# A change to a kernel

A Trainium2 kernel in Tile. Each change is traced through the code before it is run; then its result is given, and at the end why.

## The inputs

From the reference program:

~~~python
kernel_name = 'mk_prb_d1_jaxref_r4_0970cb'
_drawn_inputs = setup_inputs
def setup_inputs(seed: int=0):
    np.random.seed(seed)
    _w = jnp.asarray
    def _L0_attn_setup():
        import jax, jax.numpy as jnp
        import numpy as np
        B, L, D = (2, 512, 256)
        H, HD = (16, 64)
        LD = 64
        key = jax.random.key(seed)
        ks = jax.random.split(key, 6)
        s = lambda fan_in: 1.0 / np.sqrt(fan_in)
        x_bld = jax.random.normal(ks[0], (B, L, D), dtype=jnp.float32)
        Wq = jax.random.normal(ks[1], (D, H, HD), dtype=jnp.float32) * s(D)
        Wkv_down = jax.random.normal(ks[2], (D, LD), dtype=jnp.float32) * s(D)
        Wk_up = jax.random.normal(ks[3], (LD, H, HD), dtype=jnp.float32) * s(LD)
        Wv_up = jax.random.normal(ks[4], (LD, H, HD), dtype=jnp.float32) * s(LD)
        Wout = jax.random.normal(ks[5], (H, HD, D), dtype=jnp.float32) * s(H * HD)
        return {'x_bld': x_bld, 'Wq': Wq, 'Wkv_down': Wkv_down, 'Wk_up': Wk_up, 'Wv_up': Wv_up, 'Wout': Wout}
    _L0_attn_in = _L0_attn_setup()
    def _L0_ffn_setup():
        import jax, jax.numpy as jnp
        import numpy as np
        D_MODEL = 256
        key = jax.random.key(seed)
        k_x, k_w, k_a1, k_a2 = jax.random.split(key, 4)
        x = jax.random.normal(k_x, (4, 512, D_MODEL), dtype=jnp.float32)
        weight = jax.random.normal(k_w, (D_MODEL, D_MODEL), dtype=jnp.float32) * 0.02
        aux_weight1 = jax.random.normal(k_a1, (D_MODEL, D_MODEL), dtype=jnp.float32) * 0.02
        aux_weight2 = jax.random.normal(k_a2, (D_MODEL, D_MODEL), dtype=jnp.float32) * 0.02
        bias = jnp.zeros((D_MODEL,), dtype=jnp.float32)
        return {'x': x, 'weight': weight, 'aux_weight1': aux_weight1, 'aux_weight2': aux_weight2, 'bias': bias}
    _L0_ffn_in = _L0_ffn_setup()
    _d = {'L0_attn_x_bld': _L0_attn_in['x_bld'], 'L0_attn_Wq': _L0_attn_in['Wq'], 'L0_attn_Wkv_down': _L0_attn_in['Wkv_down'], 'L0_attn_Wk_up': _L0_attn_in['Wk_up'], 'L0_attn_Wv_up': _L0_attn_in['Wv_up'], 'L0_attn_Wout': _L0_attn_in['Wout'], 'L0_ffn_weight': _L0_ffn_in['weight'], 'L0_ffn_aux_weight1': _L0_ffn_in['aux_weight1'], 'L0_ffn_aux_weight2': _L0_ffn_in['aux_weight2'], 'L0_ffn_bias': _L0_ffn_in['bias']}
    _x0 = _d['L0_attn_x_bld']
    _d['L0_attn_x_bld'] = jax.random.normal(jax.random.fold_in(jax.random.key(seed), 1), (8, 1024, 256), dtype=_x0.dtype)
    del _x0
    return _d
def setup_inputs(seed=0):
    import zlib
    import numpy as np
    out = dict(_drawn_inputs(seed))
    spreads = {'L0_ffn_bias': (0.0, 0.1)}
    factors = {}
    for name, (base, spread) in spreads.items():
        noise = np.random.default_rng([zlib.crc32(name.encode()), seed]).standard_normal(out[name].shape)
        drawn = base * np.exp(spread * noise) if base else spread * noise
        out[name] = jnp.asarray(drawn.astype(out[name].dtype))
    for name, factor in factors.items():
        out[name] = (out[name] * factor).astype(out[name].dtype)
    return out
~~~

## The kernel

This version passes the check below.

~~~python
import math
from contextlib import ExitStack
import concourse.bass as bass
import concourse.tile as tile
from concourse import mybir
from concourse.masks import make_identity
from concourse._compat import with_exitstack
F32 = mybir.dt.float32
FR = mybir.dt.float32r
F16 = mybir.dt.float16
BF = mybir.dt.bfloat16
I32 = mybir.dt.int32
AF = mybir.ActivationFunctionType
ALU = mybir.AluOpType
AX = mybir.AxisListType
PSUM = bass.MemoryType.PSUM
EPS = 1e-5
POOL_LO = (2, 6)
LO_MOD = 9
XB = 2
PB = 4
HB = 7
YB = 4
LEAD_Q = 2.5
LEAD_M = 1.4
LAG_HI = 0
LAG_LO = 0
LAG_PV = 3
LAG_PV0 = 3
GROUP = 1
FIN = 0.12
POST_BY = 0.6
PREP_FROM = 0.05
PREP_BY = 0.65
SHIFT = 4.0 * math.log(2.0)
@with_exitstack
def kernel_body(
    ctx: ExitStack,
    tc: tile.TileContext,
    x: bass.AP,
    wq: bass.AP,
    wdown: bass.AP,
    wkup: bass.AP,
    wvup: bass.AP,
    wout: bass.AP,
    fw: bass.AP,
    fa1: bass.AP,
    fa2: bass.AP,
    fbias: bass.AP,
    out: bass.AP,
):
    nc = tc.nc
    B, L, D = x.shape
    H = wq.shape[1]
    NP = H // 2
    NB = L // 128
    NT = L // 512
    assert D == 256 and wq.shape[2] == 64 and wdown.shape[1] == 64
    const = ctx.enter_context(tc.tile_pool(name="const", bufs=1))
    ident = const.tile([128, 128], F32, name="ident")
    make_identity(nc, ident)
    mask = const.tile([128, 512], BF, name="mask")
    nc.gpsimd.memset(mask, 0.0)
    nc.gpsimd.affine_select(
        out=mask[:, 384:512],
        in_=mask[:, 384:512],
        pattern=[[-1, 128]],
        compare_op=ALU.is_ge,
        fill=-3.0e38,
        base=0,
        channel_multiplier=1,
    )
    junk = const.tile([128, 512], BF, name="junk")
    shift = const.tile([128, 1], F32, name="shift")
    nc.gpsimd.memset(shift, SHIFT)
    GH = const.tile([128, 2, NP, 128], FR, name="GH")
    GL = const.tile([128, 2, NP, 128], FR, name="GL")
    VOH = const.tile([128, NP, 256], FR, name="VOH")
    VOL = const.tile([128, NP, 256], FR, name="VOL")
    WDH = const.tile([128, 2, 128], FR, name="WDH")
    WDL = const.tile([128, 2, 128], FR, name="WDL")
    W3H = const.tile([128, 2, 256], FR, name="W3H")
    W3L = const.tile([128, 2, 256], FR, name="W3L")
    BI = const.tile([2, 256], FR, name="BI")
    ON2 = const.tile([2, 128], FR, name="ON2")
    def dma(dst, src):
        nc.sync.dma_start(dst.bitcast(F32), src.bitcast(F32))
    def split(hi, lo, src):
        nc.scalar.copy(hi, src)
        nc.vector.tensor_tensor(lo, src, hi.bitcast(F32), ALU.subtract)
    with tc.tile_pool(name="wst", bufs=1) as ws, tc.tile_pool(
        name="wrot", bufs=2
    ) as wr, tc.tile_pool(name="wps", bufs=4, space=PSUM) as wp:
        wd = ws.tile([128, 2, 64], F32, name="wd")
        nc.sync.dma_start(wd, wdown.rearrange("(a p) c -> p a c", p=128))
        wqs = ws.tile([128, 2, H * 64], F32, name="wqs")
        nc.sync.dma_start(wqs, wq.rearrange("(a p) h k -> p a (h k)", p=128))
        wks = ws.tile([64, H * 64], F32, name="wks")
        nc.scalar.dma_start(wks, wkup.rearrange("c h k -> c (h k)"))
        wvs = ws.tile([64, H * 64], F32, name="wvs")
        nc.scalar.dma_start(wvs, wvup.rearrange("c h k -> c (h k)"))
        wos = ws.tile([128, NP, 256], F32, name="wos")
        nc.sync.dma_start(wos, wout.rearrange("(p h) k o -> (h k) p o", h=2))
        fws = ws.tile([128, 2, 256], F32, name="fws")
        nc.scalar.dma_start(fws, fw.rearrange("(a p) d -> p a d", p=128))
        a1s = ws.tile([128, 2, 256], F32, name="a1s")
        nc.scalar.dma_start(a1s, fa1.rearrange("(a p) d -> p a d", p=128))
        a2s = ws.tile([128, 2, 256], F32, name="a2s")
        nc.scalar.dma_start(a2s, fa2.rearrange("(a p) d -> p a d", p=128))
        bs = ws.tile([1, 256], F32, name="bs")
        nc.sync.dma_start(bs, fbias.rearrange("(a d) -> a d", a=1))
        pt = wp.tile([64, 256], F32, tag="wp", name="pt")
        for a in range(2):
            nc.tensor.transpose(pt[:, a * 128 : (a + 1) * 128], wd[:, a, :], ident)
        wdt = ws.tile([64, 256], F32, name="wdt")
        nc.scalar.copy(wdt, pt)
        wabs = ws.tile([64, 256], F32, name="wabs")
        nc.scalar.activation(wabs, wdt, AF.Abs)
        mx = ws.tile([64, 1], F32, name="mx")
        nc.vector.tensor_reduce(mx, wabs, AX.X, ALU.max)
        nc.vector.tensor_scalar(mx, mx, 2.0 ** -60, 2.0 ** 60, ALU.max, ALU.min)
        sg = ws.tile([64, 1], F32, name="sg")
        nc.vector.tensor_scalar(
            sg.bitcast(I32), mx.bitcast(I32), 0x7F800000, None, ALU.bitwise_and
        )
        rs = ws.tile([64, 1], F32, name="rs")
        nc.vector.tensor_scalar(
            rs.bitcast(I32), sg.bitcast(I32), -1, 254 << 23, ALU.mult, ALU.add
        )
        sk = ws.tile([64, 1], F32, name="sk")
        nc.vector.tensor_scalar(sk, sg, 0.125, None, ALU.mult)
        wdd = ws.tile([64, 256], F32, name="wdd")
        nc.vector.tensor_scalar(wdd, wdt, rs, None, ALU.mult)
        pd = wp.tile([128, 2, 64], F32, tag="wp", name="pd")
        for a in range(2):
            nc.tensor.transpose(
                pd[:, a, :], wdd[:, a * 128 : (a + 1) * 128], ident[:64, :64]
            )
        for r in range(2):
            split(WDH[:, :, r * 64 : r * 64 + 64], WDL[:, :, r * 64 : r * 64 + 64], pd)
        wksc = ws.tile([64, H * 64], F32, name="wksc")
        nc.vector.tensor_scalar(wksc, wks, sk, None, ALU.mult)
        wvsc = ws.tile([64, H * 64], F32, name="wvsc")
        nc.vector.tensor_scalar(wvsc, wvs, sg, None, ALU.mult)
        bdk = [ws.tile([128, 128], F32, name=f"bdk{i}") for i in range(2)]
        bdv = [ws.tile([128, 128], F32, name=f"bdv{i}") for i in range(2)]
        for t in bdk + bdv:
            nc.gpsimd.memset(t, 0.0)
        for p in range(NP):
            cs = slice(p * 128, (p + 1) * 128)
            pq = wp.tile([128, 256], F32, tag="wp", name="pq")
            for a in range(2):
                nc.tensor.transpose(pq[:, a * 128 : (a + 1) * 128], wqs[:, a, cs], ident)
            wqt = wr.tile([128, 256], F32, name="wqt")
            nc.scalar.copy(wqt, pq)
            pk = wp.tile([128, 128], F32, tag="wp", name="pk")
            nc.tensor.transpose(pk[:, 0:64], wksc[:, cs], ident[:64, :64])
            nc.tensor.transpose(pk[:, 64:128], wvsc[:, cs], ident[:64, :64])
            bk, bv = bdk[p % 2], bdv[p % 2]
            for r in range(2):
                rr = slice(r * 64, r * 64 + 64)
                nc.vector.tensor_copy(bk[rr, rr], pk[rr, 0:64])
                nc.vector.tensor_copy(bv[rr, rr], pk[rr, 64:128])
            pg = wp.tile([128, 2, 128], F32, tag="wp", name="pg")
            for a in range(2):
                nc.tensor.matmul(
                    pg[:, a, :], wqt[:, a * 128 : (a + 1) * 128], bk, start=True, stop=True
                )
            split(GH[:, :, p, :], GL[:, :, p, :], pg)
            pv = wp.tile([128, 256], F32, tag="wp", name="pv")
            nc.tensor.matmul(pv, bv, wos[:, p, :], start=True, stop=True)
            split(VOH[:, p, :], VOL[:, p, :], pv)
        wtt = ws.tile([128, 2, 256], F32, name="wtt")
        t1 = ws.tile([128, 2, 256], F32, name="t1")
        for a in range(2):
            pw = wp.tile([128, 256], F32, tag="wp", name="pw")
            for c in range(2):
                nc.tensor.transpose(
                    pw[:, c * 128 : (c + 1) * 128], fws[:, c, a * 128 : (a + 1) * 128], ident
                )
            nc.scalar.copy(wtt[:, a, :], pw)
        for e in range(2):
            p1 = wp.tile([128, 256], F32, tag="wp", name="p1")
            for a in range(2):
                nc.tensor.matmul(
                    p1,
                    a1s[:, a, e * 128 : (e + 1) * 128],
                    wtt[:, a, :],
                    start=(a == 0),
                    stop=(a == 1),
                )
            nc.scalar.copy(t1[:, e, :], p1)
        for c in range(2):
            p3 = wp.tile([128, 256], F32, tag="wp", name="p3")
            for e in range(2):
                nc.tensor.matmul(
                    p3,
                    t1[:, e, c * 128 : (c + 1) * 128],
                    a2s[:, e, :],
                    start=(e == 0),
                    stop=(e == 1),
                )
            split(W3H[:, c, :], W3L[:, c, :], p3)
        bhl = ws.tile([1, 256], FR, name="bhl")
        blo = ws.tile([1, 256], FR, name="blo")
        split(bhl, blo, bs)
        dma(BI[0:1, :], bhl)
        dma(BI[1:2, :], blo)
        nc.gpsimd.memset(ON2.bitcast(F32), 1.0)
    xp = ctx.enter_context(tc.tile_pool(name="xp", bufs=2))
    hp = ctx.enter_context(tc.tile_pool(name="hp", bufs=2))
    sp = ctx.enter_context(tc.tile_pool(name="sp", bufs=4))
    pp = ctx.enter_context(tc.tile_pool(name="pp", bufs=4))
    ps_s = ctx.enter_context(tc.tile_pool(name="ps_s", bufs=3, space=PSUM))
    ps_m = ctx.enter_context(tc.tile_pool(name="ps_m", bufs=2, space=PSUM))
    ps_a = ctx.enter_context(tc.tile_pool(name="ps_a", bufs=1, space=PSUM))
    ps_x = ctx.enter_context(tc.tile_pool(name="ps_x", bufs=2, space=PSUM))
    xb, xn_s, CK1, CK2, VV, XH, XL = {}, {}, {}, {}, {}, {}, {}
    HT, XT, YT, Y, MX = {}, {}, {}, {}, {}
    cnt = {"lo": 0}
    def stats(b):
        t = xp.tile([128, NB, 256], F32, tag="x", name="xb")
        xb[b] = t
        for h in range(2):
            nh = NB // 2
            nc.sync.dma_start(
                t[:, h * nh : (h + 1) * nh, :],
                x[b, h * nh * 128 : (h + 1) * nh * 128, :].rearrange(
                    "(n p) d -> p n d", p=128
                ),
            )
        for _ in range(4):
            yield
        st = sp.tile([128, NB, 6], F32, tag="bst", name="st", bufs=2)
        mv = sp.tile([128, NB, 2], F32, tag="mv", name="mv", bufs=2)
        for i in range(NB):
            nc.vector.bn_stats(st[:, i, :], t[:, i, :])
            yield
        for i in range(NB):
            nc.vector.bn_aggr(mv[:, i, :], st[:, i, :])
        yield
        v = sp.tile([128, NB], F32, tag="v", name="v", bufs=2)
        r = sp.tile([128, NB], F32, tag="r", name="r", bufs=2)
        w = sp.tile([128, NB], F32, tag="w", name="w", bufs=2)
        xn_s[b] = (mv, r)
        nc.vector.tensor_scalar(v, mv[:, :, 1], EPS, None, ALU.add)
        yield
        nc.vector.tensor_scalar(
            r.bitcast(I32), v.bitcast(I32), 1, None, ALU.arith_shift_right
        )
        yield
        nc.vector.tensor_scalar(
            r.bitcast(I32), r.bitcast(I32), -1, 0x5F3759DF, ALU.mult, ALU.add
        )
        nc.vector.tensor_scalar(v, v, -0.5, None, ALU.mult)
        yield
        for _ in range(3):
            nc.vector.tensor_tensor(w, r, r, ALU.mult)
            yield
            nc.vector.tensor_tensor(w, w, v, ALU.mult)
            yield
            nc.vector.scalar_tensor_tensor(r, w, 1.5, r, ALU.add, ALU.mult)
            yield
    NSTAT = 4 + NB + 1 + 3 + 9
    def normalize(b, T, g):
        mv, r = xn_s[b]
        xns = []
        for k in range(2):
            i = T * 4 + g * 2 + k
            xn = sp.tile([128, 256], F32, tag="xn", name="xn", bufs=4)
            nc.vector.tensor_scalar(
                xn, xb[b][:, i, :], mv[:, i, 0:1], r[:, i : i + 1], ALU.subtract, ALU.mult
            )
            xns.append(xn)
        return xns
    def prep_x(b, T, g, xns):
        if g == 0:
            XH[b, T] = hp.tile([128, 2, 512], FR, tag="xH", name="xH")
            XL[b, T] = hp.tile([128, 2, 512], FR, tag="xL", name="xL")
        xH, xL = XH[b, T], XL[b, T]
        ps = ps_x.tile([128, 2, 256], F32, tag="px", name="psx")
        for k, xn in enumerate(xns):
            for a in range(2):
                nc.tensor.transpose(
                    ps[:, a, k * 128 : (k + 1) * 128], xn[:, a * 128 : (a + 1) * 128], ident
                )
        cs = slice(g * 256, (g + 1) * 256)
        split(xH[:, :, cs], xL[:, :, cs], ps)
    def prep_c(b, T):
        if T == 0:
            CK1[b] = xp.tile([128, L], FR, tag="ck1", name="ck1")
            CK2[b] = xp.tile([65, L], FR, tag="ck2", name="ck2")
            VV[b] = xp.tile([128, NB, 130], F16, tag="vv", name="vv")
            nc.gpsimd.memset(CK2[b][64:65, :].bitcast(F32), 1.0)
            nc.gpsimd.memset(VV[b][:, :, 128:130], 1.0)
        ck1, ck2, vv = CK1[b], CK2[b], VV[b]
        xH, xL = XH[b, T], XL[b, T]
        cs = slice(T * 512, (T + 1) * 512)
        ps = ps_x.tile([128, 512], F32, tag="px", name="psc")
        n = 0
        for w_, x_ in ((WDH, xH), (WDH, xL), (WDL, xH)):
            for a in range(2):
                nc.tensor.matmul(ps, w_[:, a, :], x_[:, a, :], start=(n == 0), stop=(n == 5))
                n += 1
        nc.scalar.copy(ck2[0:64, cs], ps[0:64, :])
        nc.scalar.copy(ck1[64:128, cs], ps[64:128, :])
        nc.vector.tensor_tensor(
            ck1[0:64, cs], ps[0:64, :], ck2[0:64, cs].bitcast(F32), ALU.subtract
        )
        c32 = sp.tile([64, 512], F32, tag="c32", name="c32", bufs=1)
        nc.scalar.copy(c32, ps[0:64, :])
        yield
        pv = ps_x.tile([128, 4, 64], F32, tag="px", name="psv")
        for j in range(4):
            nc.tensor.transpose(
                pv[:, j, :], c32[:, j * 128 : (j + 1) * 128], ident[:64, :64]
            )
        js = slice(T * 4, T * 4 + 4)
        nc.scalar.copy(vv[:, js, 64:128], pv)
        nc.vector.tensor_tensor(vv[:, js, 0:64], pv, vv[:, js, 64:128], ALU.subtract)
    def ffn(b, T, ii):
        xH, xL = XH[b, T], XL[b, T]
        cs = slice(ii * 128, (ii + 1) * 128)
        ps = ps_x.tile([128, 256], F32, tag="px", name="psf")
        n = 0
        for x_, w_ in ((xH, W3H), (xL, W3H), (xH, W3L)):
            for a in range(2):
                nc.tensor.matmul(ps, x_[:, a, cs], w_[:, a, :], start=(n == 0), stop=False)
                n += 1
        nc.tensor.matmul(ps, ON2, BI, start=False, stop=True)
        th = sp.tile([128, 256], F32, tag="th", name="th", bufs=2)
        nc.scalar.activation(th, ps, AF.Tanh)
        xs = xb[b][:, T * 4 + ii, :]
        nc.gpsimd.tensor_tensor(xs, xs, th, ALU.add)
    def proj_q(b, T, p):
        xH, xL = XH[b, T], XL[b, T]
        ps = ps_x.tile([128, 512], F32, tag="px", name="psq")
        n = 0
        for w_, x_ in ((GH, xH), (GH, xL), (GL, xH)):
            for a in range(2):
                nc.tensor.matmul(
                    ps, w_[:, a, p, :], x_[:, a, :], start=(n == 0), stop=(n == 5)
                )
                n += 1
        qh = hp.tile([128, 512], FR, tag="qh", name="qh", bufs=3)
        ql = hp.tile([128, 512], FR, tag="ql", name="ql", bufs=3)
        split(qh, ql, ps)
        HT[b, T, p] = (qh, ql)
        yield
    def max_pass(b, T, p):
        qh, ql = HT[b, T, p]
        for h in range(2):
            rr = slice(h * 64, h * 64 + 64)
            xt = hp.tile([128, 512], FR, tag=f"xt{h}", name=f"xt{h}", bufs=XB)
            yt = hp.tile([65, 512], FR, tag=f"yt{h}", name=f"yt{h}", bufs=XB)
            XT[b, T, p, h] = xt
            YT[b, T, p, h] = yt
            dma(xt[0:64, :], qh[rr, :])
            dma(xt[64:128, :], qh[rr, :])
            dma(yt[0:64, :], ql[rr, :])
        Mx = sp.tile([128, 2, 4], F32, tag="mx", name="Mx", bufs=3)
        cks = (CK2[b], CK1[b])
        m0 = {}
        for ii in range(4):
            for c in range(T + 1):
                for h in range(2):
                    rr = slice(h * 64, h * 64 + 64)
                    st = qh[rr, ii * 128 : (ii + 1) * 128]
                    n = 512 if c < T else (ii + 1) * 128
                    pm = ps_m.tile([128, 512], F32, tag="pm", name="pm")
                    nc.tensor.matmul(
                        pm[:, :n], st, cks[h][rr, c * 512 : c * 512 + n], start=True, stop=True
                    )
                    if c < T:
                        m0[h] = sp.tile([128, 1], F32, tag="m0", name="m0", bufs=8)
                        nc.vector.tensor_reduce(m0[h], pm, AX.X, ALU.max)
                    else:
                        nc.vector.tensor_tensor_reduce(
                            out=junk[:, :n],
                            in0=pm[:, :n],
                            in1=mask[:, 512 - n : 512],
                            scale=1.0,
                            scalar=m0[h] if T else -3.0e38,
                            op0=ALU.add,
                            op1=ALU.max,
                            accum_out=Mx[:, h, ii : ii + 1],
                        )
                    yield
        MX[b, T, p] = Mx
    def max_finish(b, T, p):
        Mx = MX[b, T, p]
        pt = ps_x.tile([8, 128], F32, tag="px", name="psm")
        nc.tensor.transpose(pt, Mx.rearrange("p h i -> p (h i)"), ident)
        mt = sp.tile([8, 128], FR, tag="mt", name="mt", bufs=2)
        nc.scalar.activation(mt, pt, AF.Identity, bias=shift[0:8, :], scale=-1.0)
        for h in range(2):
            dma(
                YT[b, T, p, h][64:65, :].rearrange("o (i q) -> o i q", i=4),
                mt[h * 4 : h * 4 + 4, :],
            )
    def banks(T):
        j0 = 4 * T
        A, Bk = [], []
        for h, lst in ((0, A), (1, Bk)):
            for j in range(j0):
                lst.append([(h, j, 0, 512, False)])
            lst.append([(h, j0, 0, 512, True)])
            lst.append([(h, j0 + 1, 128, 384, True), (h, j0 + 3, 384, 128, True)])
        mid = [[(0, j0 + 2, 256, 256, True), (1, j0 + 2, 256, 256, True)]]
        return A + mid + Bk
    def diag_view(P, s):
        if s == 256:
            return P.rearrange("p (a c) -> p a c", a=2)[:, :, 0:128]
        return P.rearrange("p (a c) -> p a c", c=128)[:, 0:4:3, :]
    class Bank:
        pass
    def scores(unit, pieces):
        b, T, p = unit
        ck1, ck2 = CK1[b], CK2[b]
        k = Bank()
        k.unit, k.pieces = unit, pieces
        ps = ps_s.tile([128, 512], F32, tag="ps", name="pss")
        off = 0
        k.diag = []
        for (h, j, q0, n, dg) in pieces:
            ks = slice(j * 128, (j + 1) * 128)
            nc.tensor.matmul(
                ps[:, off : off + n],
                ck1[:, ks],
                XT[b, T, p, h][:, q0 : q0 + n],
                start=True,
                stop=False,
            )
            nc.tensor.matmul(
                ps[:, off : off + n],
                ck2[:, ks],
                YT[b, T, p, h][:, q0 : q0 + n],
                start=False,
                stop=True,
            )
            if dg:
                k.diag.append(off)
            off += n
        P = pp.tile([128, 512], F32, tag="P", name="P", bufs=PB)
        k.P = P
        nc.scalar.activation(P, ps, AF.Exp)
        if k.diag:
            if len(k.diag) == 1:
                v, pat = P[:, 0:128], [[1, 128]]
            else:
                v, pat = diag_view(P, k.diag[1]), [[0, 2], [1, 128]]
            nc.gpsimd.affine_select(
                out=v,
                in_=v,
                pattern=pat,
                compare_op=ALU.is_ge,
                fill=0.0,
                base=0,
                channel_multiplier=-1,
            )
        return k
    def cast_hi(k):
        k.hi = pp.tile([128, 512], F16, tag="hi", name="hi", bufs=HB)
        nc.scalar.copy(k.hi, k.P)
    def cast_lo(k):
        k.lo = pp.tile([128, 512], F16, tag="lo", name="lo", bufs=HB)
        cnt["lo"] += 1
        eng = nc.gpsimd if cnt["lo"] % LO_MOD in POOL_LO else nc.vector
        eng.tensor_tensor(k.lo, k.P, k.hi, ALU.subtract)
    accs = {}
    def weighted(k, head):
        b, T, p = k.unit
        vv = VV[b]
        off = 0
        for (h, j, q0, n, dg) in k.pieces:
            if h == head:
                if (k.unit, h) not in accs:
                    accs[k.unit, h] = [
                        ps_a.tile([128, 4, 66], F32, tag="acc", name="acc"),
                        [0] * 4,
                        0,
                    ]
                rec = accs[k.unit, h]
                acc = rec[0]
                for ii in range(q0 // 128, q0 // 128 + n // 128):
                    o = off + ii * 128 - q0
                    hi, lo = k.hi[:, o : o + 128], k.lo[:, o : o + 128]
                    f = sum(rec[1]) == 0
                    l = sum(rec[1]) == 16 * T + 9
                    nc.tensor.matmul(
                        acc[:, ii, 0:65], hi, vv[:, j, 64:129], start=f, stop=False
                    )
                    nc.tensor.matmul(
                        acc[:, ii, 0:64], hi, vv[:, j, 0:64], start=False, stop=False
                    )
                    nc.tensor.matmul(
                        acc[:, ii, 0:65], lo, vv[:, j, 64:129], start=False, stop=l
                    )
                    rec[1][ii] += 1
                    rec[2] += l
                if rec[2]:
                    if (b, T) not in Y:
                        Y[b, T] = [
                            hp.tile([128, 2, H, 65], F32, tag="y", name="y", bufs=YB)
                            for _ in range(2)
                        ]
                    for g in range(2):
                        nc.scalar.copy(
                            Y[b, T][g][:, :, 2 * p + h, :], acc[:, 2 * g : 2 * g + 2, 0:65]
                        )
                    del accs[k.unit, h]
                    cnt[b, T] = cnt.get((b, T), 0) + 1
            off += n
    def rescale(b, T, ii):
        yu = Y[b, T][ii // 2][:, ii % 2, :, :]
        rl = sp.tile([128, H, 1], F32, tag="rl", name="rl", bufs=2)
        nc.vector.reciprocal(rl, yu[:, :, 64:65])
        y = hp.tile([128, H * 64], F32, tag="yn", name="yn", bufs=1)
        nc.gpsimd.tensor_tensor(
            y.rearrange("p (h c) -> p h c", c=64),
            yu[:, :, 0:64],
            rl.to_broadcast([128, H, 64]),
            ALU.mult,
        )
        return y
    def posts(hidx):
        b, T = halves[hidx]
        y = rescale(b, T, 0)
        yield
        yield
        for ii in range(4):
            yH = hp.tile([128, NP, 128], FR, tag="yH", name="yH", bufs=1)
            yL = hp.tile([128, NP, 128], FR, tag="yL", name="yL", bufs=1)
            for g in range(0, NP, 4):
                n = min(4, NP - g)
                ps = ps_x.tile([128, 4, 128], F32, tag="px", name="psy")
                for k in range(n):
                    nc.tensor.transpose(
                        ps[:, k, :], y[:, (g + k) * 128 : (g + k + 1) * 128], ident
                    )
                split(yH[:, g : g + n, :], yL[:, g : g + n, :], ps[:, :n, :])
                yield
            if ii < 3:
                y = rescale(b, T, ii + 1)
            po = ps_x.tile([128, 256], F32, tag="px", name="pso")
            n = 0
            for p in range(NP):
                for y_, w_ in ((yH, VOH), (yL, VOH), (yH, VOL)):
                    nc.tensor.matmul(
                        po, y_[:, p, :], w_[:, p, :], start=(n == 0), stop=(n == 3 * NP - 1)
                    )
                    n += 1
                if p % 2 and p < NP - 1:
                    yield
            i = T * 4 + ii
            o = sp.tile([128, 256], F32, tag="o", name="o", bufs=2)
            nc.vector.tensor_tensor(o, po, xb[b][:, i, :], ALU.add)
            nc.sync.dma_start(out[b, i * 128 : (i + 1) * 128, :], o)
            yield
    units = [(b, T, p) for b in range(B) for T in range(NT) for p in range(NP)]
    halves = [(b, T) for b in range(B) for T in range(NT)]
    NU = len(units)
    def prep(hidx):
        b, T = halves[hidx]
        if T == 0:
            yield from stats(b)
        xs = []
        for g in range(2):
            xs.append(normalize(b, T, g))
            yield
        for g in range(2):
            prep_x(b, T, g, xs[g])
            yield
        yield from prep_c(b, T)
        yield
        for ii in range(4):
            ffn(b, T, ii)
            yield
    class Stream:
        def __init__(self, make, total, npieces, need=None):
            self.need = need
            self.make, self.total, self.npieces = make, total, npieces
            self.u, self.k, self.g = 0, 0, None
        def pos(self):
            return self.u + (self.k / self.npieces(self.u) if self.u < self.total else 0)
        def to(self, target):
            while self.u < self.total and self.pos() < target - 1e-9:
                if self.g is None:
                    if self.need:
                        self.need(self.u)
                    self.g = self.make(self.u)
                try:
                    next(self.g)
                    self.k += 1
                except StopIteration:
                    self.g = None
                    self.u += 1
                    self.k = 0
    def nmax(u):
        return 8 if units[u][1] == 0 else 16
    NPREP = lambda i: 10 + (NSTAT if halves[i][1] == 0 else 0)
    NPOST = 2 + 4 * ((NP + 3) // 4 + NP // 2)
    sprep = Stream(prep, len(halves), NPREP)
    sq = Stream(lambda u: proj_q(*units[u]), NU, lambda u: 1, lambda u: sprep.to(u // NP + 1))
    sm = Stream(lambda u: max_pass(*units[u]), NU, nmax, lambda u: sq.to(u + 1))
    spost = Stream(posts, len(halves), lambda i: NPOST)
    with tc.manual_schedule():
        sprep.to(1)
        sq.to(LEAD_Q)
        sm.to(LEAD_M)
        fifo_hi, fifo_lo, fifo_pv = [], [], []
        fin = [0]
        def finish(n):
            while fin[0] < min(n, NU):
                max_finish(*units[fin[0]])
                fin[0] += 1
        def advance(n_hi, n_lo, n_pv):
            while len(fifo_hi) > n_hi:
                k = fifo_hi.pop(0)
                cast_hi(k)
                fifo_lo.append(k)
            while len(fifo_lo) > n_lo:
                k = fifo_lo.pop(0)
                cast_lo(k)
                for h in sorted({q[0] for q in k.pieces}):
                    fifo_pv.append((k, h))
            while len(fifo_pv) > n_pv:
                weighted(*fifo_pv.pop(0))
        nb = 0
        for u in range(NU):
            hidx, p = divmod(u, NP)
            bk = banks(units[u][1])
            sm.to(u + 1)
            finish(u + 1)
            for s, pieces in enumerate(bk):
                k = scores(units[u], pieces)
                f = (s + 1) / len(bk)
                sm.to(u + f + LEAD_M)
                advance(LAG_HI, LAG_LO, 999)
                fifo_hi.append(k)
                finish(int(sm.pos() - FIN))
                sq.to(u + f + LEAD_Q)
                hf = (p + f) / NP
                if hidx and cnt.get(halves[hidx - 1], 0) == H:
                    spost.to(hidx - 1 + min(1.0, hf / POST_BY))
                if hidx + 1 < len(halves):
                    sprep.to(hidx + 1 + min(1.0, max(0.0, hf - PREP_FROM) / (PREP_BY - PREP_FROM)))
                nb += 1
                if nb % GROUP == 0:
                    advance(999, 999, LAG_PV0 if units[u][1] == 0 else LAG_PV)
        advance(0, 0, 0)
        spost.to(len(halves))
_INS = [
    "L0_attn_x_bld",
    "L0_attn_Wq",
    "L0_attn_Wkv_down",
    "L0_attn_Wk_up",
    "L0_attn_Wv_up",
    "L0_attn_Wout",
    "L0_ffn_weight",
    "L0_ffn_aux_weight1",
    "L0_ffn_aux_weight2",
    "L0_ffn_bias",
]
_OUTS = [((8, 1024, 256), "float32")]
def kernel(**inputs):
    import numpy as _np
    import concourse.bacc as _bacc
    import concourse.tile as _tile
    from concourse import mybir as _mybir
    from concourse.bass_utils import run_bass_kernel_spmd as _run
    nc = _bacc.Bacc("TRN2", target_bir_lowering=False, num_devices=1)
    arrays, args = {}, []
    for name in _INS:
        a = _np.ascontiguousarray(inputs[name])
        arrays[f"in_{name}_dram"] = a
        args.append(
            nc.dram_tensor(
                f"in_{name}_dram", a.shape, _mybir.dt.from_np(a.dtype), kind="ExternalInput"
            ).ap()
        )
    for i, (shape, dtype) in enumerate(_OUTS):
        dt = _mybir.dt.from_np(_np.dtype(dtype))
        args.append(nc.dram_tensor(f"out_{i}_dram", shape, dt, kind="ExternalOutput").ap())
    with _tile.TileContext(nc) as tc:
        kernel_body(tc, *args)
    r = _run(nc, [arrays], core_ids=[0])
    got = tuple(r.results[0][f"out_{i}_dram"] for i in range(len(_OUTS)))
    return got[0]
~~~

## The check

Each version is built for the chip and then run in the instruction-level simulator with its race detector on. The run must end, and the outputs must be finite and agree with the reference within bounds. A version can fail by a data race, a semaphore race, a deadlock, NaN or inf, wrong values, a read of memory that it has not written, or a refusal by the build. The simulator fills memory that was never written with NaN and refuses most reads of bytes that still belong to an earlier tile. Tile gives a tile its slot at its first write; tiles of one tag take their slots in the order in which the code first writes them, while other ready work may be reordered; a deadlock over slots is found when the kernel is built. The race detector takes semaphore waits and drains, with what follows from them, as order. Queue order serves between TensorE's matmuls and transposes, except in the row-tile case below; on another engine it does not order a compute instruction's write after an earlier compute instruction's read, whatever the distance. It also counts as data races, when nothing orders them, two engines on one PSUM bank and 32-partition quadrant, reads included; two matmuls from different row tiles of one tiling mode into one bank and quadrant; and two Pool instructions in which different Q7 cores both read or both write the same 16 partitions, the cores being counted from each operand's start partition. A wait on an engine's compute instruction covers its earlier compute instructions. Most reads of SBUF or PSUM bytes last written under another tensor's name are refused, padding included.

## Change 1, to the kernel above

~~~diff
--- before.py
+++ after.py
@@ -15,21 +15,22 @@
 AX = mybir.AxisListType
 PSUM = bass.MemoryType.PSUM
 EPS = 1e-5
-POOL_LO = (2, 6)
-LO_MOD = 9
+POOL_LO = 4
+LO_MOD = 10
+SB = 2
+MB = 3
 XB = 2
-PB = 4
-HB = 7
+PB = 3
+HB = 4
 YB = 4
 LEAD_Q = 2.5
 LEAD_M = 1.4
 LAG_HI = 0
 LAG_LO = 0
-LAG_PV = 3
-LAG_PV0 = 3
-GROUP = 1
+LAG_PV = 0
+LAG_PV0 = 0
 FIN = 0.12
-POST_BY = 0.6
+POST_BY = 0.95
 PREP_FROM = 0.05
 PREP_BY = 0.65
 SHIFT = 4.0 * math.log(2.0)
@@ -83,8 +84,8 @@
     W3L = const.tile([128, 2, 256], FR, name="W3L")
     BI = const.tile([2, 256], FR, name="BI")
     ON2 = const.tile([2, 128], FR, name="ON2")
-    def dma(dst, src):
-        nc.sync.dma_start(dst.bitcast(F32), src.bitcast(F32))
+    def dma(dst, src, eng=None):
+        (eng or nc.sync).dma_start(dst.bitcast(F32), src.bitcast(F32))
     def split(hi, lo, src):
         nc.scalar.copy(hi, src)
         nc.vector.tensor_tensor(lo, src, hi.bitcast(F32), ALU.subtract)
@@ -211,12 +212,12 @@
     hp = ctx.enter_context(tc.tile_pool(name="hp", bufs=2))
     sp = ctx.enter_context(tc.tile_pool(name="sp", bufs=4))
     pp = ctx.enter_context(tc.tile_pool(name="pp", bufs=4))
-    ps_s = ctx.enter_context(tc.tile_pool(name="ps_s", bufs=3, space=PSUM))
-    ps_m = ctx.enter_context(tc.tile_pool(name="ps_m", bufs=2, space=PSUM))
+    ps_s = ctx.enter_context(tc.tile_pool(name="ps_s", bufs=SB, space=PSUM))
+    ps_m = ctx.enter_context(tc.tile_pool(name="ps_m", bufs=MB, space=PSUM))
     ps_a = ctx.enter_context(tc.tile_pool(name="ps_a", bufs=1, space=PSUM))
     ps_x = ctx.enter_context(tc.tile_pool(name="ps_x", bufs=2, space=PSUM))
     xb, xn_s, CK1, CK2, VV, XH, XL = {}, {}, {}, {}, {}, {}, {}
-    HT, XT, YT, Y, MX = {}, {}, {}, {}, {}
+    HT, XT, YT, Y, MX, RL = {}, {}, {}, {}, {}, {}
     cnt = {"lo": 0}
     def stats(b):
         t = xp.tile([128, NB, 256], F32, tag="x", name="xb")
@@ -310,6 +311,8 @@
         c32 = sp.tile([64, 512], F32, tag="c32", name="c32", bufs=1)
         nc.scalar.copy(c32, ps[0:64, :])
         yield
+        yield
+        yield
         pv = ps_x.tile([128, 4, 64], F32, tag="px", name="psv")
         for j in range(4):
             nc.tensor.transpose(
@@ -347,17 +350,19 @@
         split(qh, ql, ps)
         HT[b, T, p] = (qh, ql)
         yield
+    def assemble(b, T, p):
+        qh, ql = HT[b, T, p]
+        xt = hp.tile([128, 2, 512], FR, tag="xt", name="xt", bufs=XB)
+        yt = hp.tile([65, 2, 512], FR, tag="yt", name="yt", bufs=XB)
+        XT[b, T, p] = xt
+        YT[b, T, p] = yt
+        for h in range(2):
+            rr = slice(h * 64, h * 64 + 64)
+            dma(xt[0:64, h, :], qh[rr, :])
+            dma(xt[64:128, h, :], qh[rr, :])
+            dma(yt[0:64, h, :], ql[rr, :])
     def max_pass(b, T, p):
         qh, ql = HT[b, T, p]
-        for h in range(2):
-            rr = slice(h * 64, h * 64 + 64)
-            xt = hp.tile([128, 512], FR, tag=f"xt{h}", name=f"xt{h}", bufs=XB)
-            yt = hp.tile([65, 512], FR, tag=f"yt{h}", name=f"yt{h}", bufs=XB)
-            XT[b, T, p, h] = xt
-            YT[b, T, p, h] = yt
-            dma(xt[0:64, :], qh[rr, :])
-            dma(xt[64:128, :], qh[rr, :])
-            dma(yt[0:64, :], ql[rr, :])
         Mx = sp.tile([128, 2, 4], F32, tag="mx", name="Mx", bufs=3)
         cks = (CK2[b], CK1[b])
         m0 = {}
@@ -385,7 +390,7 @@
                             op1=ALU.max,
                             accum_out=Mx[:, h, ii : ii + 1],
                         )
-                    yield
+                    yield 70 + n
         MX[b, T, p] = Mx
     def max_finish(b, T, p):
         Mx = MX[b, T, p]
@@ -395,139 +400,131 @@
         nc.scalar.activation(mt, pt, AF.Identity, bias=shift[0:8, :], scale=-1.0)
         for h in range(2):
             dma(
-                YT[b, T, p, h][64:65, :].rearrange("o (i q) -> o i q", i=4),
+                YT[b, T, p][64:65, h, :].rearrange("o (i q) -> o i q", i=4),
                 mt[h * 4 : h * 4 + 4, :],
             )
     def banks(T):
         j0 = 4 * T
-        A, Bk = [], []
-        for h, lst in ((0, A), (1, Bk)):
-            for j in range(j0):
-                lst.append([(h, j, 0, 512, False)])
-            lst.append([(h, j0, 0, 512, True)])
-            lst.append([(h, j0 + 1, 128, 384, True), (h, j0 + 3, 384, 128, True)])
-        mid = [[(0, j0 + 2, 256, 256, True), (1, j0 + 2, 256, 256, True)]]
-        return A + mid + Bk
-    def diag_view(P, s):
-        if s == 256:
-            return P.rearrange("p (a c) -> p a c", a=2)[:, :, 0:128]
-        return P.rearrange("p (a c) -> p a c", c=128)[:, 0:4:3, :]
+        full = lambda h, j: ([((h,), j, 0, 512)], ())
+        A = [full(0, j) for j in range(j0)] + [([((0,), j0, 0, 512)], (0,))]
+        Bk = [full(1, j) for j in range(j0)] + [([((1,), j0, 0, 512)], (0,))]
+        mid = [
+            ([((0, 1), j0 + 1, 128, 256)], (0, 256)),
+            ([((0, 1), j0 + 1, 384, 128), ((0, 1), j0 + 3, 384, 128)], (256, 384)),
+            ([((0, 1), j0 + 2, 256, 256)], (0, 256)),
+        ]
+        seq = A + mid + Bk
+        return [seq[i : i + 2] for i in range(0, len(seq), 2)]
     class Bank:
         pass
-    def scores(unit, pieces):
+    def scores(unit, group):
         b, T, p = unit
         ck1, ck2 = CK1[b], CK2[b]
+        xt, yt = XT[b, T, p], YT[b, T, p]
         k = Bank()
-        k.unit, k.pieces = unit, pieces
-        ps = ps_s.tile([128, 512], F32, tag="ps", name="pss")
-        off = 0
-        k.diag = []
-        for (h, j, q0, n, dg) in pieces:
-            ks = slice(j * 128, (j + 1) * 128)
-            nc.tensor.matmul(
-                ps[:, off : off + n],
-                ck1[:, ks],
-                XT[b, T, p, h][:, q0 : q0 + n],
-                start=True,
-                stop=False,
+        k.unit, k.width = unit, 512 * len(group)
+        k.blocks = []
+        k.P = pp.tile([128, 1024], F32, tag="P", name="P", bufs=PB)
+        for g, (prods, diag) in enumerate(group):
+            ps = ps_s.tile([128, 512], F32, tag="ps", name="pss")
+            off = 0
+            for hs, j, q0, n in prods:
+                ks = slice(j * 128, (j + 1) * 128)
+                m = n * len(hs)
+                if len(hs) == 1:
+                    xv, yv = xt[:, hs[0], q0 : q0 + n], yt[:, hs[0], q0 : q0 + n]
+                    dst = ps[:, off : off + n]
+                else:
+                    xv, yv = xt[:, :, q0 : q0 + n], yt[:, :, q0 : q0 + n]
+                    dst = ps[:, off : off + m].rearrange("p (h n) -> p h n", h=2)
+                nc.tensor.matmul(dst, ck1[:, ks], xv, start=True, stop=False)
+                nc.tensor.matmul(dst, ck2[:, ks], yv, start=False, stop=True)
+                for i, h in enumerate(hs):
+                    for c in range(0, n, 128):
+                        k.blocks.append((h, j, (q0 + c) // 128, g * 512 + off + i * n + c))
+                off += m
+            P = k.P[:, g * 512 : (g + 1) * 512]
+            nc.scalar.activation(P, ps, AF.Exp)
+            if diag:
+                if len(diag) == 1:
+                    v, pat = P[:, 0:128], [[1, 128]]
+                elif diag[1] - diag[0] == 256:
+                    v = P.rearrange("p (a c) -> p a c", a=2)[:, :, 0:128]
+                    pat = [[0, 2], [1, 128]]
+                else:
+                    v = P[:, 256:512].rearrange("p (a c) -> p a c", a=2)
+                    pat = [[0, 2], [1, 128]]
+                nc.gpsimd.affine_select(
+                    out=v,
+                    in_=v,
+                    pattern=pat,
+                    compare_op=ALU.is_ge,
+                    fill=0.0,
+                    base=0,
+                    channel_multiplier=-1,
+                )
+            yield k
+        return
+    def cast_hi(k):
+        k.hi = pp.tile([128, 1024], F16, tag="hi", name="hi", bufs=HB)
+        nc.scalar.copy(k.hi[:, : k.width], k.P[:, : k.width])
+    def cast_lo(k):
+        k.lo = pp.tile([128, 1024], F16, tag="lo", name="lo", bufs=HB)
+        for o in range(0, k.width, 512):
+            cnt["lo"] += 1
+        pool = cnt["lo"] % LO_MOD < POOL_LO if k.width > 512 else False
+        if pool:
+            nc.gpsimd.tensor_tensor(
+                k.lo[:, 512:1024], k.P[:, 512:1024], k.hi[:, 512:1024], ALU.subtract
             )
-            nc.tensor.matmul(
-                ps[:, off : off + n],
-                ck2[:, ks],
-                YT[b, T, p, h][:, q0 : q0 + n],
-                start=False,
-                stop=True,
-            )
-            if dg:
-                k.diag.append(off)
-            off += n
-        P = pp.tile([128, 512], F32, tag="P", name="P", bufs=PB)
-        k.P = P
-        nc.scalar.activation(P, ps, AF.Exp)
-        if k.diag:
-            if len(k.diag) == 1:
-                v, pat = P[:, 0:128], [[1, 128]]
-            else:
-                v, pat = diag_view(P, k.diag[1]), [[0, 2], [1, 128]]
-            nc.gpsimd.affine_select(
-                out=v,
-                in_=v,
-                pattern=pat,
-                compare_op=ALU.is_ge,
-                fill=0.0,
-                base=0,
-                channel_multiplier=-1,
-            )
-        return k
-    def cast_hi(k):
-        k.hi = pp.tile([128, 512], F16, tag="hi", name="hi", bufs=HB)
-        nc.scalar.copy(k.hi, k.P)
-    def cast_lo(k):
-        k.lo = pp.tile([128, 512], F16, tag="lo", name="lo", bufs=HB)
-        cnt["lo"] += 1
-        eng = nc.gpsimd if cnt["lo"] % LO_MOD in POOL_LO else nc.vector
-        eng.tensor_tensor(k.lo, k.P, k.hi, ALU.subtract)
+        w = 512 if pool else k.width
+        nc.vector.tensor_tensor(k.lo[:, :w], k.P[:, :w], k.hi[:, :w], ALU.subtract)
     accs = {}
+    fifo_done = []
     def weighted(k, head):
         b, T, p = k.unit
         vv = VV[b]
-        off = 0
-        for (h, j, q0, n, dg) in k.pieces:
-            if h == head:
-                if (k.unit, h) not in accs:
-                    accs[k.unit, h] = [
-                        ps_a.tile([128, 4, 66], F32, tag="acc", name="acc"),
-                        [0] * 4,
-                        0,
+        for h, j, ii, o in k.blocks:
+            if h != head:
+                continue
+            if (k.unit, h) not in accs:
+                accs[k.unit, h] = [ps_a.tile([128, 4, 66], F32, tag="acc", name="acc"), 0]
+            rec = accs[k.unit, h]
+            acc = rec[0]
+            hi, lo = k.hi[:, o : o + 128], k.lo[:, o : o + 128]
+            f = rec[1] == 0
+            rec[1] += 1
+            l = rec[1] == 16 * T + 10
+            nc.tensor.matmul(acc[:, ii, 0:65], hi, vv[:, j, 64:129], start=f, stop=False)
+            nc.tensor.matmul(acc[:, ii, 0:64], hi, vv[:, j, 0:64], start=False, stop=False)
+            nc.tensor.matmul(acc[:, ii, 0:65], lo, vv[:, j, 64:129], start=False, stop=l)
+            if l:
+                if (b, T) not in Y:
+                    Y[b, T] = [
+                        hp.tile([128, 2, H, 64], F32, tag="y", name="y", bufs=YB)
+                        for _ in range(2)
                     ]
-                rec = accs[k.unit, h]
-                acc = rec[0]
-                for ii in range(q0 // 128, q0 // 128 + n // 128):
-                    o = off + ii * 128 - q0
-                    hi, lo = k.hi[:, o : o + 128], k.lo[:, o : o + 128]
-                    f = sum(rec[1]) == 0
-                    l = sum(rec[1]) == 16 * T + 9
-                    nc.tensor.matmul(
-                        acc[:, ii, 0:65], hi, vv[:, j, 64:129], start=f, stop=False
+                    RL[b, T] = sp.tile([128, 4, H], F32, tag="rl", name="rl", bufs=2)
+                nc.vector.reciprocal(RL[b, T][:, :, 2 * p + h], acc[:, :, 64])
+                for g in range(2):
+                    nc.scalar.copy(
+                        Y[b, T][g][:, :, 2 * p + h, :], acc[:, 2 * g : 2 * g + 2, 0:64]
                     )
-                    nc.tensor.matmul(
-                        acc[:, ii, 0:64], hi, vv[:, j, 0:64], start=False, stop=False
-                    )
-                    nc.tensor.matmul(
-                        acc[:, ii, 0:65], lo, vv[:, j, 64:129], start=False, stop=l
-                    )
-                    rec[1][ii] += 1
-                    rec[2] += l
-                if rec[2]:
-                    if (b, T) not in Y:
-                        Y[b, T] = [
-                            hp.tile([128, 2, H, 65], F32, tag="y", name="y", bufs=YB)
-                            for _ in range(2)
-                        ]
-                    for g in range(2):
-                        nc.scalar.copy(
-                            Y[b, T][g][:, :, 2 * p + h, :], acc[:, 2 * g : 2 * g + 2, 0:65]
-                        )
-                    del accs[k.unit, h]
-                    cnt[b, T] = cnt.get((b, T), 0) + 1
-            off += n
+                del accs[k.unit, h]
+                fifo_done.append(0)
+                cnt[b, T] = cnt.get((b, T), 0) + 1
     def rescale(b, T, ii):
         yu = Y[b, T][ii // 2][:, ii % 2, :, :]
-        rl = sp.tile([128, H, 1], F32, tag="rl", name="rl", bufs=2)
-        nc.vector.reciprocal(rl, yu[:, :, 64:65])
-        y = hp.tile([128, H * 64], F32, tag="yn", name="yn", bufs=1)
+        rl = RL[b, T][:, ii, :].unsqueeze(2)
         nc.gpsimd.tensor_tensor(
-            y.rearrange("p (h c) -> p h c", c=64),
-            yu[:, :, 0:64],
-            rl.to_broadcast([128, H, 64]),
-            ALU.mult,
+            yu, yu, rl.to_broadcast([128, H, 64]), ALU.mult
         )
-        return y
+        return yu.rearrange("p h c -> p (h c)")
     def posts(hidx):
         b, T = halves[hidx]
         y = rescale(b, T, 0)
-        yield
-        yield
+        for _ in range(8):
+            yield
         for ii in range(4):
             yH = hp.tile([128, NP, 128], FR, tag="yH", name="yH", bufs=1)
             yL = hp.tile([128, NP, 128], FR, tag="yL", name="yL", bufs=1)
@@ -573,6 +570,7 @@
             yield
         yield from prep_c(b, T)
         yield
+        yield
         for ii in range(4):
             ffn(b, T, ii)
             yield
@@ -590,65 +588,77 @@
                         self.need(self.u)
                     self.g = self.make(self.u)
                 try:
-                    next(self.g)
-                    self.k += 1
+                    self.k += next(self.g) or 1
                 except StopIteration:
                     self.g = None
                     self.u += 1
                     self.k = 0
     def nmax(u):
-        return 8 if units[u][1] == 0 else 16
-    NPREP = lambda i: 10 + (NSTAT if halves[i][1] == 0 else 0)
-    NPOST = 2 + 4 * ((NP + 3) // 4 + NP // 2)
+        T = units[u][1]
+        return 2 * (4 * 70 + 1280 + 4 * T * 582)
+    NPREP = lambda i: 13 + (NSTAT if halves[i][1] == 0 else 0)
+    NPOST = 8 + 4 * ((NP + 3) // 4 + NP // 2)
     sprep = Stream(prep, len(halves), NPREP)
     sq = Stream(lambda u: proj_q(*units[u]), NU, lambda u: 1, lambda u: sprep.to(u // NP + 1))
     sm = Stream(lambda u: max_pass(*units[u]), NU, nmax, lambda u: sq.to(u + 1))
     spost = Stream(posts, len(halves), lambda i: NPOST)
+    sprep.to(1)
+    sq.to(LEAD_Q)
+    sm.to(LEAD_M)
+    fifo_hi, fifo_lo, fifo_pv = [], [], []
+    fin = [0]
+    def finish(n):
+        while fin[0] < min(n, NU):
+            max_finish(*units[fin[0]])
+            fin[0] += 1
+    def advance(n_hi, n_lo):
+        while len(fifo_hi) > n_hi:
+            k = fifo_hi.pop(0)
+            cast_hi(k)
+            fifo_lo.append(k)
+        while len(fifo_lo) > n_lo:
+            k = fifo_lo.pop(0)
+            cast_lo(k)
+            for h in sorted({q[0] for q in k.blocks}):
+                fifo_pv.append((k, h))
+    def products(n_pv):
+        done = len(fifo_done)
+        while len(fifo_pv) > n_pv and (len(fifo_done) == done or n_pv == 0):
+            weighted(*fifo_pv.pop(0))
     with tc.manual_schedule():
-        sprep.to(1)
-        sq.to(LEAD_Q)
-        sm.to(LEAD_M)
-        fifo_hi, fifo_lo, fifo_pv = [], [], []
-        fin = [0]
-        def finish(n):
-            while fin[0] < min(n, NU):
-                max_finish(*units[fin[0]])
-                fin[0] += 1
-        def advance(n_hi, n_lo, n_pv):
-            while len(fifo_hi) > n_hi:
-                k = fifo_hi.pop(0)
-                cast_hi(k)
-                fifo_lo.append(k)
-            while len(fifo_lo) > n_lo:
-                k = fifo_lo.pop(0)
-                cast_lo(k)
-                for h in sorted({q[0] for q in k.pieces}):
-                    fifo_pv.append((k, h))
-            while len(fifo_pv) > n_pv:
-                weighted(*fifo_pv.pop(0))
-        nb = 0
         for u in range(NU):
             hidx, p = divmod(u, NP)
-            bk = banks(units[u][1])
+            groups = banks(units[u][1])
+            nbk = sum(len(g) for g in groups)
             sm.to(u + 1)
+            if u == 0:
+                assemble(*units[0])
             finish(u + 1)
-            for s, pieces in enumerate(bk):
-                k = scores(units[u], pieces)
-                f = (s + 1) / len(bk)
-                sm.to(u + f + LEAD_M)
-                advance(LAG_HI, LAG_LO, 999)
+            s = 0
+            for group in groups:
+                for k in scores(units[u], group):
+                    s += 1
+                    f = s / nbk
+                    sm.to(u + f + LEAD_M)
+                    advance(LAG_HI, LAG_LO)
+                    if s == 1 and u + 1 < NU:
+                        sq.to(u + 2)
+                        assemble(*units[u + 1])
+                    finish(int(sm.pos() - FIN))
+                    sq.to(u + f + LEAD_Q)
+                    hf = (p + f) / NP
+                    if hidx and cnt.get(halves[hidx - 1], 0) == H:
+                        spost.to(hidx - 1 + min(1.0, hf / POST_BY))
+                    if hidx + 1 < len(halves):
+                        sprep.to(
+                            hidx
+                            + 1
+                            + min(1.0, max(0.0, hf - PREP_FROM) / (PREP_BY - PREP_FROM))
+                        )
+                products(LAG_PV0 if units[u][1] == 0 else LAG_PV)
                 fifo_hi.append(k)
-                finish(int(sm.pos() - FIN))
-                sq.to(u + f + LEAD_Q)
-                hf = (p + f) / NP
-                if hidx and cnt.get(halves[hidx - 1], 0) == H:
-                    spost.to(hidx - 1 + min(1.0, hf / POST_BY))
-                if hidx + 1 < len(halves):
-                    sprep.to(hidx + 1 + min(1.0, max(0.0, hf - PREP_FROM) / (PREP_BY - PREP_FROM)))
-                nb += 1
-                if nb % GROUP == 0:
-                    advance(999, 999, LAG_PV0 if units[u][1] == 0 else LAG_PV)
-        advance(0, 0, 0)
+        advance(0, 0)
+        products(0)
         spost.to(len(halves))
 _INS = [
     "L0_attn_x_bld",
~~~

### Trace

1. The diff, hunk by hunk.
- Constants: `POOL_LO` becomes an integer threshold, `SB = 2`, `MB = 3`, `PB = 3`, `HB = 4`, `LAG_PV` and `LAG_PV0` become 0, and `GROUP` is dropped.
- `dma` gains an optional engine.
- PSUM pools: `ps_s` has 2 slots and `ps_m` has 3. `ps_a` stays at 1 and `ps_x` at 2.
- `prep_c` and `prep` get extra yields.
- `assemble` takes the copies out of `max_pass`. The tags xt0, xt1, yt0 and yt1 become `xt` and `yt`, each with a head axis.
- `max_pass` yields a weight, and `max_finish` writes row 64 of the new `yt`.
- `banks` gives groups of two banks, with three mixed-head banks in the middle.
- `scores` is a generator over a 1024-column P. `cast_hi` and `cast_lo` work on 1024 columns.
- `weighted` walks blocks, takes a reciprocal from PSUM and keeps 64 columns in Y.
- `rescale` works in place; tag `yn` is gone.
- The streams use weighted positions. The prologue leaves `manual_schedule`. `advance` is split, and `products` drains `fifo_pv`.

2. PSUM space: 2 + 3 + 1 + 2 = 8 banks. That is exactly the eight banks that exist, so the pools fit.

3. SBUF space, in bytes per partition.
- const: G and VO 32768, WD 2048, W3 4096, ident 512, mask and junk 2048, shift 32, BI 1024, ON2 512. Sum 43040.
- xp: 16384 + 8192 + 8192 + 4160 = 36928.
- hp: xH/xL 16384, qh/ql 12288, xt/yt 16384, y 4·8192 = 32768, yH/yL 8192. Sum 86016.
- sp: xn 4096, c32 2048, th 2048, o 2048, mt 1024, rl 512, and the small ones about 1056. Sum 12832.
- pp: P 3·4096 = 12288, and hi and lo 8192 each. Sum 28672.

The total is 207488 against about 208 KiB, so it fits.

4. Do the diagonal blocks stay right? For T=0, `A` is `([((0,), 0, 0, 512)], (0,))`, with its diagonal at offset 0. mid0 holds j=1, q0=128, n=256 for both heads, with diagonals at 0 and 256. mid1 holds j=1, q0=384 (offsets 0 and 128, both full) and j=3, q0=384 (offsets 256 and 384, both diagonal). Its view `P[:, 256:512]` covers exactly those. mid2 holds j=2, q0=256, with diagonals at 0 and 256. Blocks per head come to 4 + 2 + 1 + 1 + 2 = 10, which matches `16 * T + 10`. The arithmetic is right.

5. Are the accumulate flags in the score banks sound? In mid1 the second product's `start=True` clears the bits of the whole bank. By then the first product has had its stop, and nothing adds to it afterwards. The data survives, as the Trainium skill's PSUM page says that only bits are cleared. That suspicion closes.

6. Are xt and yt written before they are read? `if u == 0: assemble(*units[0])` precedes `finish(1)`. In the prologue `sm.to(1.4)` only runs max passes and never touches YT. For later units, `assemble(*units[u + 1])` runs at s==1, before `finish(int(sm.pos() - FIN))` can reach u+2. At s==1 of unit u, `sm` stands near u + 1.4 + f. With T=0, f = 0.2, so pos is about u+1.6, and `int(pos - 0.12)` = u+1. At f=1 it is u+2.4, which gives u+2, and unit u+1 is assembled by then. With XB=2, units u and u+1 hold the two slots, and u+2 waits on scores issued earlier in program order. These accesses are in order.

7. Engine legality. The `reciprocal` reads PSUM on VectorE with one tensor input, and writes fp32 to SBUF. The Pool subtract and the in-place `rescale` use SBUF only. The moving operand `xt[:, :, q0 : q0 + n]` has two free dims and at most 512 columns. All are allowed.

8. Does the single `acc` slot survive the new head order? The line is `ps_a ... bufs=1`, and an accumulator is created at the first block of its (unit, head). For unit 0, seq = A, mid0, mid1, mid2, B, which is grouped as G0=[A, mid0], G1=[mid1, mid2], G2=[B].
- G0 scores: `products` finds nothing, and then `fifo_hi.append(G0)`.
- G1 scores: the first yield runs `advance(0, 0)`, so G0 is cast. `sorted({q[0] for q in k.blocks})` gives heads 0 and 1, so `fifo_pv` = (G0,0), (G0,1).
- `products(0)`: because `n_pv == 0` the loop pops both.
- `weighted(G0, 0)` creates acc for head 0 and does 4 + 2 = 6 of its 10 blocks. `l` is never true, so nothing is copied out.
- `weighted(G0, 1)` finds no key for head 1, creates a second `acc` tile, and issues its first matmul with `start=True`.
- The remaining four blocks of head 0 are in G1. They come from `weighted(G1, 0)`, issued after G2's scores, that is, later on TensorE.

9. Following the slot: head 1's first write needs the one slot of tag `acc`. That slot is released only after every accessor of head 0's tile, including the matmuls of (G1,0) and the reciprocal and copies at block 10. Those matmuls stand behind head 1's matmul in the TensorE order. The whole loop is under `tc.manual_schedule()`, so the written order is kept on the queue. Head 1 waits on head 0's release, and head 0's last blocks wait behind head 1.

10. Did the old order avoid this? It placed all other pieces of head 0 before the one mixed bank, where head 0 had its last two blocks, and `weighted` for head 0 ran first, with its copies. Only then was head 1's acc written. In the new order the first mixed bank comes with four blocks of head 0 still to do.

11. Is T=1 any better? A has 5 banks, mid 3 and B 5, and the third group is [A4, mid0]. Head 0 has 16 + 4 + 2 = 22 of 26 blocks when head 1 opens. The cycle is the same. The `fifo_done` condition does not delay head 1, as it only counts completed heads and is bypassed at `n_pv == 0`.

12. The P, hi and lo slots: each P is read by its casts one group later, so 3 slots serve. hi and lo are consumed in the same trip, so 4 serve. The in-place `rescale` of Y is ordered by tile dependencies. No other fault was found.

13. Weighing. The `acc` cycle is met in unit 0, on every schedule that the manual order permits, and a deadlock over slots is found when the kernel is built. The one doubt is whether manual scheduling would let TensorE pass the blocked matmul, which no printed line suggests. The forecast is a deadlock over tag `acc`.

Verdict before the run: it deadlocks (chance of passing: 6 in 100).

### Result

The version deadlocked.

~~~text
DeadlockException: Deadlock detected!
Tile acc_694 (needed by I-695, InstMatmult from kernel.py::498) is waiting for a slot of tag 'acc' (without tag= or offset=, a tile's tag is its name) of pool 'ps_a' (bufs=1); all of that tag's slots are held by acc_675.
Tile xt_760 (needed by I-762, InstDMACopy from kernel.py::88) is waiting for a slot of tag 'xt' (without tag= or offset=, a tile's tag is its name) of pool 'hp' (bufs=2); all of that tag's slots are held by xt_580, xt_603.
If the tiles on a line above must be live at the same time, raise bufs= for their tag or give some of them another tag.
  line 695, in kernel: with _tile.TileContext(nc) as tc:
~~~

## Trying a fix

Steps 8 and 9 found it: acc_675 is unit 0's head 0, acc_694 head 1, opened by I-695; xt_760 is likely unit 2's copy, stalled behind it. A repair must finish head 0 before opening head 1; reordering keeps `MB = 3`, which a second accumulator bank would cost.

~~~diff
--- before.py
+++ after.py
@@ -622,7 +622,11 @@
             for h in sorted({q[0] for q in k.blocks}):
                 fifo_pv.append((k, h))
+        fifo_pv.sort(key=lambda e: (e[0].unit, e[1]))
     def products(n_pv):
         done = len(fifo_done)
         while len(fifo_pv) > n_pv and (len(fifo_done) == done or n_pv == 0):
+            k, h = fifo_pv[0]
+            if h and (k.unit, 0) in accs:
+                break
             weighted(*fifo_pv.pop(0))
     with tc.manual_schedule():
~~~

The stable sort puts head 0's blocks first, and the break holds head 1 until head 0 has its 10 or 26 blocks and its copies. Only the group with mid0 is held for one more trip, so `HB = 4` suffices, and xt's old scores are no longer stuck. PSUM stays at 8 banks. The risk is a race or wrong value hidden by the failed build, since nothing has been simulated yet. Chance of passing: 88 in 100.

The patched version passed the check.

The pass confirms that closing head 0 first ends the deadlock; on a chip the patched version was not run. It cures the fault, delaying only mid0's head 1 products. Correction to "A repair must finish head 0 before opening head 1": by the code a second `acc` slot would also do, though this was not run, and its bank could come from `ps_s`, not only from `MB = 3`. `ps_x` could not spare one: `posts` leaves `pso` open over its yields, while `proj_q` and `max_finish` write other `px` tiles on TensorE, so one slot would deadlock there in the same way. The sort and the break were not tested apart.

## Why change 1 failed

The rule is Tile's: a tag with one slot gives it to the next tile only after every access of the tile before. `tc.manual_schedule()` keeps the written order, so an access that is needed for the release must not stand behind the write that waits for it. Before the change, the one mixed bank came when head 0 lacked only that bank's blocks, and `weighted` ran head 0 first.

On a chip. The build stops while the instructions are being ordered, so no program exists and nothing reaches a chip.

The trace in hindsight. The forecast was right, and steps 8 and 9 decided it by walking G0 and G1 through `products(0)` against the single `acc` slot. The count of 6 blocks in step 8 agrees with the message: at three matmuls a block they are the 18 instructions between the two `acc` tiles. The doubt in step 13, whether TensorE might pass the blocked matmul, is settled: the build found no such order. The space sum of 207488 and the T=1 count of 22 of 26 recount correctly. The trace did not foresee the xt_760 line, which is likely only a consequence, and the patched version passes with `xt` untouched. Steps 4 to 7 and 12, which cleared the diagonals, flags, copies, engines and other slots, agree with that pass.

To carry over. When a change reorders or regroups work that feeds accumulators in a one-slot tag under a manual schedule, list the order in which each accumulator is opened and finished. It is a deadlock when a second one's first write is queued ahead of an access that the first one's release needs, such as its last matmul. A copy out on another engine is a fault only if it waits, directly or through other work, behind that write.
